# A change to a kernel

A Trainium2 kernel in raw Bass. Each change is traced through the code before it is run; then its result is given, and at the end why.

## The inputs

From the reference program:

~~~python
kernel_name = 'mk_macaron_d2_jaxref_r8_3252b5'
~~~

The reference program's inputs, by name, type and shape:

~~~text
L0_attn_x: float32 [16, 256, 128]
L0_attn_w_qkv: float32 [384, 128]
L0_attn_w_gated: float32 [128, 128]
L0_attn_w_proj: float32 [128, 128]
L0_attn_gn_weight: float32 [128]
L0_attn_gn_bias: float32 [128]
L0_ffn_rW1: float32 [128, 512]
L0_ffn_rb1: float32 [512]
L0_ffn_rW2: float32 [512, 512]
L0_ffn_rb2: float32 [512]
L0_ffn_rW3: float32 [512, 8]
L0_ffn_rb3: float32 [8]
L0_ffn_eW1: float32 [8, 128, 512]
L0_ffn_eb1: float32 [8, 512]
L0_ffn_eW2: float32 [8, 512, 128]
L0_ffn_eb2: float32 [8, 128]
L1_attn_w_qkv: float32 [384, 128]
L1_attn_w_proj: float32 [128, 128]
L1_attn_b_proj: float32 [128]
L1_ffn_wq: float32 [128, 128]
L1_ffn_wk: float32 [128, 128]
L1_ffn_wv: float32 [128, 128]
L1_ffn_wp: float32 [128, 128]
L1_ffn_wo: float32 [128, 128]
L1_ffn_ln1_g: float32 [128]
L1_ffn_ln1_b: float32 [128]
L1_ffn_ln2_g: float32 [128]
L1_ffn_ln2_b: float32 [128]
L1_ffn_sel_w: float32 [128, 32]
L1_ffn_keys: float32 [32, 128, 128]
L1_ffn_values: float32 [32, 128, 128]
~~~

## The kernel

This version passes the check below. Parts that the changes do not touch are left out, as marked.

~~~python
from contextlib import ExitStack
import numpy as np
import concourse.bass as bass
from concourse import mybir
F32 = mybir.dt.float32
F32R = mybir.dt.float32r
BF16 = mybir.dt.bfloat16
U32 = mybir.dt.uint32
I32 = mybir.dt.int32
ALU = mybir.AluOpType
ACT = mybir.ActivationFunctionType
AX = mybir.AxisListType
P = 128
B, T, C = 16, 256, 128
TT = T // P
H, HD = 16, 8
QUAD = 4
E0, HID, CAP = 8, 512, 40
# ... lines 19 to 25 stand in the diff
REGION = E1 * SHARE + E1 * P
EPS = 1e-5
SLOTS = 6
ROWS = 96
KROWS = ROWS + 3 * H // 2
# ... lines 31 to 42 left out
class Pool_:
# ... lines 44 to 50 left out
    def sb(self, name, shape, dt=F32):
        return self.ctx.enter_context(self.nc.sbuf_tensor(f"{self.tag}_{name}", shape, dt))
    def ps(self, name, shape, dt=F32):
        return self.ctx.enter_context(self.nc.psum_tensor(f"{self.tag}_{name}", shape, dt))
    def sem(self, name):
        self.sems.append(self.nc.alloc_semaphore(f"{self.tag}_{name}"))
        return self.sems[-1]
def is_first(s, at=0):
# ... lines 59 to 61 left out
def before(item, n=1):
# ... lines 63 to 65 left out
def routed_ffn(nc, tag, x_sb, k, w):
    G, GT, NB = B // 2, 4, 4
# ... lines 68 to 71 left out
    W = GT * P
    HR, KR = 4, 3
    x_g = x_sb[:, :, :].rearrange("p (g t) c -> p g t c", t=GT)
    with ExitStack() as ctx:
# ... lines 76 to 79 left out
        xt = a.sb("xt", [P, W])
# ... lines 81 to 99 left out
        for s in range(G + 3):
            group, q, e = s - 1, (s - 2) // 2, 4 * (s % 2)
            route, given, expert, closed = s < G, 0 <= group < G, 2 <= s < G + 2, s >= 4 and s % 2 == 0
# ... lines 103 to 135 left out
        def ring(name):
            taken = a.sem(f"{name}_taken")
            names = {item for item, _ in orders[name]}
            return Bench(a.ps(name, [P, 2, 512]), a.sem(f"{name}_filled"), {item: taken for item in names}, orders[name])
        ra, rv, ea, ev = ring("ra"), ring("rv"), ring("ea"), ring("ev")
        ra_taken, rv_taken, ea_taken, ev_taken = ra.emptied["x"], rv.emptied["h1"], ea.emptied["slots"], ev.emptied["slots"]
        (ln_stats, ln_aggr, ln_veps, ln_rstd, xn_ready, top_ready, lg_ready, ex_ready, den_step, sc_ready, best_step,
         mask_step, off_ready, d_ready, g_ready, padded, xt_ready, h1_ready, zeroed, ks_zeroed) = [a.sem(n) for n in (
             "ln_stats ln_aggr ln_veps ln_rstd xn_ready top_ready lg_ready ex_ready den_step sc_ready best_step "
             "mask_step off_ready d_ready g_ready padded xt_ready h1_ready zeroed ks_zeroed").split()]
        zero, zero_set, zero_in = a.sb("zero", [P, FILL * C]), a.sem("zero_set"), a.sem("zero_in")
# ... lines 147 to 162 left out
        def _(pe):
# ... lines 164 to 234 left out
            def count(g):
# ... lines 236 to 308 left out
            for s in range(G + 3):
                group, q, e = s - 1, (s - 2) // 2, 4 * (s % 2)
                route, given, expert, closed = s < G, 0 <= group < G, 2 <= s < G + 2, s >= 4 and s % 2 == 0
# ... lines 312 to 385 left out
        def _(act):
# ... lines 387 to 450 left out
            for s in range(G + 3):
                group, q, e = s - 1, (s - 2) // 2, 4 * (s % 2)
                route, given, expert, closed = s < G, 0 <= group < G, 2 <= s < G + 2, s >= 4 and s % 2 == 0
# ... lines 454 to 510 left out
        def _(dve):
# ... lines 512 to 584 left out
                nc.vector.tensor_tensor(pos[:, :, :], rv.bank("count", g)[:, 0:GT * E0].rearrange("p (t e) -> p t e", t=GT),
                                        off[:, :, :], ALU.add).then_inc(rv_taken, 1)
# ... lines 587 to 642 left out
            for s in range(G + 3):
                group, q, e = s - 1, (s - 2) // 2, 4 * (s % 2)
                route, given, expert, closed = s < G, 0 <= group < G, 2 <= s < G + 2, s >= 4 and s % 2 == 0
# ... lines 646 to 841 left out
def retention(nc, tag, x_sb, k, io):
# ... lines 843 to 845 left out
    with ExitStack() as ctx:
# ... lines 847 to 852 left out
        xn, xt = a.sb("xn", [P, TT, C]), a.sb("xt", [P, T])
        qp, kp = a.sb("qp", [P, 2, T]), a.sb("kp", [P, 2, T])
        qk, rest = a.sb("qk", [P, 2, T]), a.sb("rest", [P, 2, T])
        parts = a.sb("parts", [P, 2, 3, 2, T], BF16)
        qs, ks = k.qs, k.ks
        scratch = nc.dram_tensor(f"{tag}_scratch", (2, 2, 6, P, T), BF16, kind="Internal").ap()
# ... lines 859 to 866 left out
        y_ps = a.ps("y", [P, 2, 512])
# ... lines 868 to 908 left out
        def _(pe):
# ... lines 910 to 930 left out
            def values(i, r):
# ... lines 932 to 1243 left out
def positions_weights(nc, a, io, w):
# ... lines 1245 to 1249 left out
    scratch = nc.dram_tensor("wp_scratch", (6, P, C), BF16, kind="Internal").ap()
# ... lines 1251 to 1259 left out
        for first, run in RUNS:
# ... lines 1261 to 1265 left out
    def split(dve):
        dve.wait_ge(w.wp_loaded, 16)
        nc.vector.tensor_copy(w.wp_parts[:, 0, :, :], w.wp[:, :, :]).then_inc(w.wp_split, 1)
        dve.wait_ge(w.wp_split, 1)
        nc.vector.tensor_tensor(w.wp_rest[:, :, :], w.wp[:, :, :], w.wp_parts[:, 0, :, :], ALU.subtract)\
            .then_inc(w.wp_split, 1)
        dve.wait_ge(w.wp_split, 2)
        nc.vector.tensor_copy(w.wp_parts[:, 1, :, :], w.wp_rest[:, :, :]).then_inc(w.wp_split, 1)
        dve.wait_ge(w.wp_split, 3)
        nc.vector.tensor_tensor(w.wp_parts[:, 2, :, :], w.wp_rest[:, :, :], w.wp_parts[:, 1, :, :], ALU.subtract)\
            .then_inc(w.wp_split, 1)
# ... lines 1277 to 1279 left out
        opening = Opening(nc, Pool_(nc, ctx, f"{tag}o"), k, w, io, None if out is None else w.room[:, 20:20 + 2 * TT, :])
# ... lines 1281 to 1287 left out
class Forerun:
    COUNT = 2
    QK, REST = (14, 27), (17, 29)
    def __init__(self, nc, a, tag, x_sb, k, io, room):
# ... lines 1292 to 1303 left out
        self.xn, self.xt = part(T).rearrange("p (t c) -> p t c", c=C), part(T)
        self.qk, self.rest = [part(2 * T).rearrange("p (u t) -> p u t", t=T) for _ in range(2)]
        self.parts = part(3 * T).bitcast(BF16).rearrange("p (n u t) -> p n u t", n=3, t=T)
        self.scratch = nc.dram_tensor(f"{tag}_scratch", (2, 2, 6, P, T), BF16, kind="Internal").ap()
# ... lines 1308 to 1351 left out
    def scalar(self, act, e, bank):
        nc = self.nc
        for i in range(self.COUNT):
            if e == 8 + 12 * i:
                act.wait_ge(self.filled, 3 * i + 1)
                nc.scalar.activation(self.xt[:, :], bank[:, 0:T], ACT.Copy).then_inc(self.taken, 1)
            if e == 11 + 12 * i:
                act.wait_ge(self.filled, 3 * i + 2)
                nc.scalar.activation(self.v[:, i, :], bank[:, 0:T], ACT.Copy).then_inc(self.taken, 1)
            if e == self.QK[i]:
                act.wait_ge(self.filled, 3 * i + 3)
                if i:
                    act.wait_ge(self.bounced, i * BOUNCED)
                    act.wait_ge(self.parts_ready, i)
                nc.scalar.activation(self.parts[:, 0, :, :], bank.rearrange("p (u t) -> p u t", u=2), ACT.Copy)
                nc.scalar.activation(self.qk[:, :, :].rearrange("p u t -> p (u t)"), bank, ACT.Copy).then_inc(self.taken, 1)
# ... lines 1368 to 1411 left out
def plain_attention(nc, tag, x_sb, k, io, begun, lead, room):
# ... lines 1413 to 1415 left out
    HALF = H // 2
# ... lines 1417 to 1419 left out
    with ExitStack() as ctx:
# ... lines 1421 to 1423 left out
        xn, xt = a.sb("xn", [P, TT, C]), a.sb("xt", [P, T])
        qk, rest = a.sb("qk", [P, 2, T]), a.sb("rest", [P, 2, T])
        parts = a.sb("parts", [P, 2, 3, 2, T], BF16)
        MADE = begun.COUNT
        q3, k3 = a.sb("q3", [KROWS, H, T], BF16), a.sb("k3", [KROWS, H, T], BF16)
        scratch = begun.scratch
# ... lines 1430 to 1436 left out
        y_sb, rz, yn, ynt = a.sb("y_sb", [P, 2, T]), a.sb("rz", [P, 2, 2 * QUAD, 2]), a.sb("yn", [P, TT, C]), a.sb("ynt", [P, T])
        ob = a.sb("ob", [P, TT, C])
        sr, st = a.ps("sr", [P, SB, 512]), a.ps("st", [P, PB, 512])
        y_ps = a.ps("y", [P, 512])
# ... lines 1441 to 1465 left out
        def at(s, n, slot, first=0):
# ... lines 1467 to 1517 left out
        def _(pe):
# ... lines 1519 to 1548 left out
            def values(i, r):
# ... lines 1550 to 1831 left out
        def _(pool):
# ... lines 1833 to 1843 left out
            def split_maxima(i, half):
# ... lines 1845 to 1849 left out
                first, second, third = (mf[:, half, :, n * HALF:(n + 1) * HALF] for n in range(3))
# ... lines 1851 to 1912 left out
class Lead:
    def __init__(self, nc, a, tag, x_sb, k, w, io):
# ... lines 1915 to 1922 left out
        self.xn, self.xt = a.sb("xn", [P, TT, C]), a.sb("xt", [P, T])
        self.qk, self.rest = a.sb("qk", [P, 2, T]), a.sb("rest", [P, 2, T])
        self.parts = a.sb("parts", [P, 2, 3, 2, T], BF16)
        self.vm = a.sb("vm", [P, 2, TT, QUAD, C])
        self.scratch = nc.dram_tensor(f"{tag}_scratch", (2, 2, 6, P, T), BF16, kind="Internal").ap()
# ... lines 1928 to 1947 left out
    def read(self, sp, i):
        sp.wait_ge(self.bounced, (i + 1) * BOUNCED)
        for u, dst in enumerate((self.k.qs, self.k.ks)):
            sp.dma_start(dst[0:USED, self.buffer(i), :, :].rearrange("s h t -> s (h t)"),
                         self.scratch[i % 2, u].rearrange("n (d h) t -> (n d) (h t)", h=H)).then_inc(self.stacked, 16)
# ... lines 1953 to 1956 left out
    def clear(self, dve):
# ... lines 1958 to 1961 left out
        nc.vector.tensor_tensor(self.pe_lo[:, :], self.yn[:, :], self.pe_hi[:, :], ALU.subtract).then_inc(self.pe_split, 1)
# ... lines 1963 to 1973 left out
    def root(self, pool, i):
# ... lines 1975 to 1982 left out
        nc.gpsimd.tensor_tensor(self.minus[:, :], self.mv[:, :, 0], k.minus_one[:, 0:TT], ALU.mult).then_inc(self.ln_minus, 1)
# ... lines 1984 to 2037 left out
    def second_part(self, act, i):
        act.wait_ge(self.rest1, i + 1)
        self.nc.scalar.activation(self.parts[:, i % 2, 1, :, :], self.rest[:, :, :], ACT.Copy).then_inc(self.part2, 1)
    def third_part(self, eng, i):
        eng.wait_ge(self.part2, i + 1)
        eng.tensor_tensor(self.parts[:, i % 2, 2, :, :], self.rest[:, :, :], self.parts[:, i % 2, 1, :, :],
                                     ALU.subtract).then_inc(self.parts_ready, 1)
class Opening:
# ... lines 2046 to 2048 left out
    def __init__(self, nc, a, k, w, io, last=None):
# ... lines 2050 to 2053 left out
        self.gates = [room[:, 16 + n, :].rearrange("p (n e) -> p n e", e=E1) for n in range(groups)]
# ... lines 2055 to 2065 left out
        self.place, self.at = a.sb("place", [P, TT, E1]), a.sb("at", [P, TT, TOPK])
        self.over, self.count = a.sb("over", [E1, SHARE // P]), a.sb("count", [E1, 1])
        self.spread, self.ends = a.sb("spread", [E1, P], BF16), a.sb("ends", [E1, 2 * E1], BF16)
        self.passed, self.width = a.sb("passed", [P, E1]), a.sb("width", [P, E1])
        self.pair, self.table = a.sb("pair", [P, 2]), a.sb("table", [1, 2 * P], I32)
        self.spare = a.sb("spare", [P, 2])
        (self.s1_stats, self.s1_aggr, self.s1_veps, self.s1_rstd, self.s1_minus, self.s1_shift, self.x2_ready, self.gate_step,
         self.mask_ready, self.counted, self.sums_ready, self.place_step, self.row_ready, self.table_step, self.table_turn,
         self.table_ready, self.fetched, self.gates_ready) = [a.sem(n) for n in (
             "s1_stats s1_aggr s1_veps s1_rstd s1_minus s1_shift x2_ready gate_step mask_ready counted sums_ready place_step row_ready "
             "table_step table_turn table_ready fetched gates_ready").split()]
        self.sent = [a.sem(f"sent{n}") for n in range(self.X2B)]
# ... lines 2078 to 2080 left out
    def root(self, pool, i):
# ... lines 2082 to 2089 left out
        nc.gpsimd.tensor_tensor(self.veps[:, :], self.mv[:, :, 0], self.rstd[:, :], ALU.mult).then_inc(self.s1_minus, 1)
        pool.wait_ge(self.s1_minus, i + 1)
        nc.gpsimd.tensor_tensor(self.nb[:, :], self.veps[:, :], k.minus_one[:, 0:TT], ALU.mult).then_inc(self.s1_shift, 1)
    def normal(self, act, i):
        act.wait_ge(self.s1_shift, i + 1)
        if i >= self.X2B:
            act.wait_ge(self.sent[i % self.X2B], len(range(i % self.X2B, min(i, SENT), self.X2B)) * self.DISPATCHED)
# ... lines 2097 to 2116 left out
    def take_selection(self, act, i, bank):
        if i:
            act.wait_ge(self.gate_step, (i - 1) * self.STEPS + (4 if i - 1 < SENT else self.STEPS))
# ... lines 2120 to 2138 left out
    def gate_kept(self, dve, i):
        dve.wait_ge(self.gate_step, i * self.STEPS + 5)
        half, first = (i - SENT) // TT, (i - SENT) % TT * TT
# ... lines 2142 to 2144 left out
        dve.sem_inc(self.gates_ready, 1)
# ... lines 2146 to 2213 left out
    def sort_counts(self, pe, bank):
        pe.wait_ge(self.sums_ready, SENT)
# ... lines 2216 to 2221 left out
    def sort_tiles(self, dve):
        self.nc.vector.tensor_reduce(self.count[:, :], self.over[:, :], AX.X, ALU.add).then_inc(self.table_step, 1)
    def sort_spread(self, dve):
        dve.wait_ge(self.table_step, 1)
        self.nc.vector.tensor_copy(self.spread[:, :], self.count[:, :].to_broadcast([E1, P])).then_inc(self.table_step, 1)
# ... lines 2227 to 2232 left out
    def sort_first(self, dve):
        self.nc.vector.tensor_tensor(self.width[:, :], self.width[:, :], self.passed[:, :], ALU.mult).then_inc(self.table_step, 1)
# ... lines 2235 to 2249 left out
def relative_attention(nc, tag, x_sb, k, io, w, opening, lead=None):
    x_b = x_sb[:, :, :].rearrange("p (b t) c -> p b t c", t=TT)
    NR, RRS, AHEAD, RAW = 16, 8, 5, 4
    SB, TURN = 2, 2
    VALUES = TURN + 5
    with ExitStack() as ctx:
        a = Pool_(nc, ctx, tag)
        led, lead = lead is not None, lead or Lead(nc, a, f"{tag}l", x_sb, k, w, io)
        xt, src, vm, yn, turn, pe_hi, pe_lo, wo = (lead.xt, lead.src, lead.vm, lead.yn, lead.turn, lead.pe_hi, lead.pe_lo, lead.wo)
# ... lines 2259 to 2264 left out
        rz, rz8, rzb = a.sb("rz", [P, TT, H]), a.sb("rz8", [P, TT, H, HD]), a.sb("rzb", [P, T])
        tmp = w.room[:, 0:2 * 2 * TT, :].rearrange("p (n u t) c -> p n u (t c)", n=2, u=2)
        rr = a.sb("rr", [P, RAW, T])
        rr_hi, rr_lo = a.sb("rr_hi", [P, RRS, T], F32R), a.sb("rr_lo", [P, RRS, T], F32R)
        s1, stats3, mv3 = opening.s1, opening.stats, opening.mv
        sr = Ring(a.ps("sr", [P, SB, 512]), a.sem("sr_filled"), a.sem("sr_emptied"), NR, SB)
        tr = [Ring(a.ps(f"tr{e}", [P, 1, 512]), a.sem(f"tr{e}_filled"), a.sem(f"tr{e}_emptied"), NR // 2, 1)
              for e in range(2)]
        y_ps = a.ps("y", [P, 512])
        desk = Desk(a.ps("desk", [P, 1, 512]), a.sem("desk_filled"), a.sem("desk_emptied"),
                    [("count", 5, SENT), ("counts", B, 1), ("table", B + 1, 1), ("rz", 3, B), ("v", 1, B), ("o", 3, B),
                     ("ends", B, 1), ("xt", 0, B), ("qk", 0, B), ("x2t", 3, B),
                     ("sel", 3, B)], 1)
        AT = {"xt": 8, "qk": 10, "x2t": 12, "sel": 14, "src": 11, "ln": 3}
        ur = Ring(a.ps("ur", [P, 2, 512]), a.sem("ur_filled"), a.sem("ur_emptied"), H, 2)
        nm_ready, av_done, rz_ready, rz8_ready, yn_ready, rr_ready, rr_hi_ready, rr_lo_ready, rr_lo_fourth = [a.sem(n) for n in (
            "nm_ready av_done rz_ready rz8_ready yn_ready rr_ready rr_hi_ready rr_lo_ready rr_lo_fourth").split()]
        s1_stats, s1_aggr, s1_shift, x2_ready = opening.s1_stats, opening.s1_aggr, opening.s1_shift, opening.x2_ready
        block = ctx.enter_context(nc.Block())
# ... lines 2284 to 2290 left out
        def relating(it, n, ahead=AHEAD):
# ... lines 2292 to 2298 left out
        def kept(e):
# ... lines 2300 to 2326 left out
        def _(pe):
# ... lines 2328 to 2367 left out
            def values(b, r):
# ... lines 2369 to 2379 left out
            def small(it, n):
# ... lines 2381 to 2400 left out
                if n == AT["qk"] and b:
                    lead.project_heads(pe, b[0], fill(it, "qk")).then_inc(desk.filled, 1)
                if n == AT["x2t"] and e and kept(e):
                    opening.turn_tokens(pe, e[0], fill(it, "x2t")).then_inc(desk.filled, 1)
                if n == AT["sel"] and e and kept(e):
                    opening.select(pe, e[0], fill(it, "sel")).then_inc(desk.filled, 1)
                if n == 0 and placed(it) is not None:
                    opening.count_tokens(pe, placed(it), fill(it, "count")).then_inc(desk.filled, 1)
                if it[0] == B and n == 0:
                    opening.sort_counts(pe, fill(it, "counts")).then_inc(desk.filled, 1)
                if it[0] == B and n == 8:
                    opening.sort_ends(pe, fill(it, "ends")).then_inc(desk.filled, 1)
                if it[0] == B + 1 and n == 0:
                    opening.sort_turn(pe, fill(it, "table")).then_inc(desk.filled, 1)
            def related(it, n):
                b, hs = relating(it, n)
                if b is not None:
                    relate(b, hs)
            def step(it):
                if attend(it) and is_first(attend(it)[0]):
# ... lines 2421 to 2447 left out
        def _(act):
# ... lines 2449 to 2468 left out
            def small(it, n):
# ... lines 2470 to 2490 left out
                if n == AT["qk"] and b:
                    lead.take_heads(act, b[0], taken(it, "qk")).then_inc(desk.emptied, 1)
                if n == AT["x2t"] and e and kept(e):
                    opening.take_tokens(act, e[0], taken(it, "x2t")).then_inc(desk.emptied, 1)
                if n == AT["sel"] and e and kept(e):
                    opening.take_selection(act, e[0], taken(it, "sel")).then_inc(desk.emptied, 1)
            def round_terms(b, hs):
# ... lines 2498 to 2500 left out
                nc.scalar.activation(rr_hi[:, hs % RRS, :], rr[:, hs % RAW, :], ACT.Copy).then_inc(rr_hi_ready, 1)
# ... lines 2502 to 2517 left out
        def _(dve):
# ... lines 2519 to 2524 left out
            def rotate(b, hs):
# ... lines 2526 to 2528 left out
                nc.vector.tensor_tensor(tmp[:, hs % 2, :, :], ur.bank(b, hs).rearrange("p (u t) -> p u t", u=2),
                                        turn[:, :, :], ALU.mult).then_inc(ur.emptied, 1)
            GATES = {5: opening.gate_inverse, 6: opening.gate_best, 9: opening.gate_index, 10: opening.gate_number, 12: opening.gate_one,
# ... lines 2532 to 2535 left out
            def small(it, n):
                b, p, e = new(it), prep(it), finish(it)
                if n == 1 and placed(it) is not None:
                    dve.wait_ge(desk.filled, desk.nth(it, "count"))
                    opening.place_tokens(dve, placed(it), desk.bank(it, "count")).then_inc(desk.emptied, 1)
                if b and n == 13:
                    dve.wait_ge(desk.emptied, desk.done(it, "qk"))
# ... lines 2543 to 2548 left out
                if i is not None:
                    if n == 6:
                        dve.wait_ge(desk.emptied, desk.done(it, "count"))
                    if n in PLACES:
                        PLACES[n](dve, i)
                if n in GATES and 0 <= it[0] - 4 < SENT:
                    GATES[n](dve, it[0] - 4)
                if n in KEPT and SENT <= it[0] - 4 < B - 1:
                    KEPT[n](dve, it[0] - 4)
                if it[0] == B and n == 1:
                    dve.wait_ge(desk.filled, desk.nth(it, "counts"))
                    opening.sort_over(dve, desk.bank(it, "counts")).then_inc(desk.emptied, 1)
                if it[0] == B and n == 3:
                    dve.wait_ge(desk.emptied, desk.done(it, "counts"))
                    opening.sort_tiles(dve)
                if it[0] == B and n == 4:
                    opening.sort_spread(dve)
                if it[0] == B and n == 9:
                    dve.wait_ge(desk.filled, desk.nth(it, "ends"))
                    opening.sort_passed(dve, desk.bank(it, "ends")).then_inc(desk.emptied, 1)
                if it[0] == B and n == 11:
                    dve.wait_ge(desk.emptied, desk.done(it, "ends"))
                    opening.sort_first(dve)
                if it[0] == B and n == 12:
                    opening.sort_rows(dve)
                if it[0] == B + 1 and n == 1:
                    dve.wait_ge(desk.filled, desk.nth(it, "table"))
                    opening.sort_table(dve, desk.bank(it, "table")).then_inc(desk.emptied, 1)
                    dve.wait_ge(desk.emptied, desk.done(it, "table"))
                    dve.sem_inc(opening.table_ready, 1)
                if e:
                    i, par = e
                    if n == 1:
                        dve.wait_ge(sr.emptied, sr.done(e, NR - 1))
                        nc.vector.reciprocal(rz[:, :, :], zs[:, par, :, :]).then_inc(rz_ready, 1)
                        dve.wait_ge(rz_ready, i + 1)
                        nc.vector.tensor_copy(rz8[:, :, :, :], rz[:, :, :].unsqueeze(3).to_broadcast([P, TT, H, HD]))\
                            .then_inc(rz8_ready, 1)
                    if n == VALUES - 3:
                        dve.wait_ge(av_done, (i + 1) * QUAD)
                        dve.wait_ge(desk.emptied, desk.done(it, "rz"))
                        nc.vector.tensor_tensor(yn[:, :], y_ps[:, 0:T], rzb[:, :], ALU.mult).then_inc(yn_ready, 1)
# ... lines 2591 to 2680 left out
def mixture(nc, tag, x_sb, k, w, opening, then=None, out=None):
    AHEAD, GB = 8, 8
    ROUNDS = TILES // QUARTET
    XB, YB, W = 8, 6, QUARTET * P
    LATE, SPLIT, LAG = B - 1, 3, 4
    NT = SENT * TT
# ... lines 2687 to 2718 stand in the diff
                eng.wait_ge(opening.sent[n], len(range(n, batches, opening.X2B)) * opening.DISPATCHED)
        def registers(eng, name, r, part):
            held = [eng.alloc_register(f"{tag}_{name}{r}_{n}") for n in range(QUARTET)]
            eng.load(held, opening.table[0:1, part * P + r * QUARTET:part * P + (r + 1) * QUARTET])
# ... lines 2723 to 2725 left out
        def _(sp):
            rows = {}
            def load(r):
                if r == 0:
                    sp.wait_ge(opening.table_ready, 1)
                    all_sent(sp, SENT)
# ... lines 2732 to 2735 left out
                    sp.dma_start(xr[:, r % XB, n, :], w.slots[bass.ds(rows[r][n], P), :]).then_inc(x_in[r % XB], 16)
            def store(r):
                sp.wait_ge(y_ready, r + 1)
                for n in range(SPLIT, QUARTET):
# ... lines 2740 to 2755 stand in the diff
            def store_mixed(g):
                sp.wait_ge(mixed, (g + 1) * GROUP * TOPK)
                store_tokens(g * GROUP)
            for r in range(ROUNDS + AHEAD):
                if r < ROUNDS:
# ... lines 2761 to 2791 stand in the diff
            def turn_x(r):
                pe.wait_ge(x_in[r % XB], 16 * QUARTET * (r // XB + 1))
                if r:
                    pe.wait_ge(xt_ready, r)
                for n in range(QUARTET):
                    mm = nc.tensor.transpose(x_ps[:, n * P:(n + 1) * P], xr[:, r % XB, n, :], k.ident)
                mm.then_inc(x_turned, 1)
            def hidden(r):
# ... lines 2800 to 2802 left out
                for n in range(QUARTET):
                    mm = nc.tensor.matmul(h_ps[:, n * P:(n + 1) * P], xt[:, r % 2, n * P:(n + 1) * P],
# ... lines 2805 to 2813 left out
            def output(r):
# ... lines 2815 to 2817 left out
                for n in range(QUARTET):
                    mm = nc.tensor.matmul(y_ps[:, n * P:(n + 1) * P], ht[:, r % 2, n * P:(n + 1) * P],
                                          values[:, bass.ds(experts[r][n], P)], start=True, stop=True)
                mm.then_inc(y_made, 1)
            def late(r):
                if r == 1:
                    opening.turn_tokens(pe, LATE, side[:, :]).then_inc(side_filled, 1)
                if r == 4:
                    pe.wait_ge(side_taken, TURN)
# ... lines 2827 to 2837 stand in the diff
                    pe.wait_ge(kept_ready, n - HB + 1)
                nc.tensor.matmul(kept_ps[n % HB], keys[:, e * P:(e + 1) * P], opening.x2d[g], start=True, stop=True)\
                    .then_inc(kept_made, 1)
# ... lines 2841 to 2849 stand in the diff
                if g:
                    pe.wait_ge(finished, g)
                for t in range(GROUP):
                    mm = nc.tensor.transpose(t_ps[:, t * P:(t + 1) * P], yt[:, t * P:(t + 1) * P], k.ident)
                mm.then_inc(sum_turned, 1)
            keys, values = [opening.kv[:, n, :, :].rearrange("p e c -> p (e c)") for n in range(2)]
            for r in range(ROUNDS + 3):
                if r < ROUNDS:
                    if r == 0:
                        pe.wait_ge(opening.table_ready, 1)
                    experts[r] = registers(nc.tensor, "expert", r, 1)
                    turn_x(r)
                if 0 <= r - 1 < ROUNDS:
                    hidden(r - 1)
                if 0 <= r - 2 < ROUNDS:
                    turn_h(r - 2)
                if r >= 3:
# ... lines 2867 to 2875 stand in the diff
                    turn_sums(n // E1 - 1)
                if then is not None and N - E1 <= n < N:
                    then.tensor(pe, n % E1, h_ps[:, :])
            turn_sums(GROUPS - 1)
        @block.scalar
        def _(act):
            def take_x(r):
# ... lines 2883 to 2885 left out
                nc.scalar.activation(xt[:, r % 2, :], x_ps[:, :], ACT.Identity, scale=w.ln[:, 2:3], bias=w.ln[:, 3:4]).then_inc(xt_ready, 1)
# ... lines 2887 to 2892 left out
            for r in range(ROUNDS + LAG):
                if r < ROUNDS:
# ... lines 2895 to 2897 left out
                if r == 1:
                    act.wait_ge(side_filled, TURN)
                    opening.take_tokens(act, LATE, side[:, :]).then_inc(side_taken, 1)
                if r == 4:
                    act.wait_ge(side_filled, SELECT)
# ... lines 2903 to 2917 stand in the diff
                dve.wait_ge(h_made, r + 1)
                if r >= 2:
                    dve.wait_ge(h_turned, r - 1)
                nc.vector.tensor_scalar(h[:, r % 2, :], h_ps[:, :], 0.0, None, ALU.max).then_inc(h_ready, 1)
            def take_y(r):
# ... lines 2923 to 2925 left out
                nc.vector.tensor_copy(y[:, r % YB, :, :].rearrange("p n c -> p (n c)"), y_ps[:, :]).then_inc(y_ready, 1)
# ... lines 2927 to 2931 left out
            def mix(i):
                for c in range(TOPK):
                    for t in range(TT):
# ... lines 2935 to 2937 left out
                        if c:
                            dve.wait_ge(mixed, i * TT * TOPK + (c - 1) * TT + t + 1)
                        nc.vector.scalar_tensor_tensor(x_t[:, n, :], back[:, n % GB, c, :], opening.half[:, n, c:c + 1], x_t[:, n, :],
                                                       ALU.mult, ALU.add).then_inc(mixed, 1)
            def late(r):
                if r == 4:
                    dve.wait_ge(side_taken, SELECT)
                    opening.gate_sum(dve, LATE)
# ... lines 2946 to 2960 stand in the diff
                nc.vector.scalar_tensor_tensor(x_t[:, first:first + GROUP, :], t_ps[:, :].rearrange("p (t c) -> p t c", c=C), 0.5,
                                               x_t[:, first:first + GROUP, :], ALU.mult, ALU.add).then_inc(finished, 1)
            for r in range(ROUNDS + 3):
                if 0 <= r - 1 < ROUNDS:
                    take_hidden(r - 1)
                if 0 <= r - 2 < ROUNDS:
# ... lines 2967 to 2970 left out
            for n in range(N):
                weigh(n)
                if n % E1 == OUT_LAG + 5 and n >= E1:
# ... lines 2974 to 2976 left out
                if then is not None and n >= N - E1:
                    if n == N - E1:
                        dve.wait_ge(mixed, then.COUNT * TT * TOPK)
# ... lines 2980 to 2983 left out
            residual(GROUPS - 1)
        @block.gpsimd
        def _(pool):
            def fetch(n):
                if n >= GB:
                    pool.wait_ge(mixed, ((n - GB) // TT + 1) * TT * TOPK)
                for c in range(TOPK):
                    nc.gpsimd.indirect_dma_start(back[:, n % GB, c, :], None, w.slots,
                                                 bass.IndirectOffsetOnAxis(ap=opening.row[:, n, c:c + 1], axis=0)).then_inc(fetched[n % GB], 16)
            opening.root(pool, LATE)
            for n in range(YB):
# ... lines 2995 to 3002 stand in the diff
class Weights:
    pass
def constants(nc, a, cst):
    k = Constants()
    table = a.sb("table", [P, cst.shape[1]])
# ... lines 3008 to 3010 left out
    k.ident = table[:, 0:P]
    k.iota40 = table[:, 2 * P:2 * P + CAP]
    k.iota8 = table[:, 2 * P + CAP:2 * P + CAP + E0]
    k.iota32 = table[:, 2 * P + CAP + E0:2 * P + CAP + E0 + E1]
    k.gather = table[:, 2 * P + CAP + E0 + E1:2 * P + CAP + 2 * E0 + E1]
    at = 2 * P + CAP + 2 * E0 + E1
    k.offset, k.start = table[:, at:at + E1], table[:, at + E1:at + E1 + 1]
# ... lines 3018 to 3023 stand in the diff
    k.loaded, k.loaded_count = a.sem("loaded"), 6
    k.x_first, k.x_rest = a.sem("x_first"), a.sem("x_rest")
    k.qs, k.ks = a.sb("qs", [P, 2, H, T], BF16), a.sb("ks", [KROWS, 2, H, T], BF16)
    return k
def load_x(nc, k, x, x_sb, w):
    with ExitStack() as ctx:
        a = Pool_(nc, ctx, "load")
        table_in = a.sem("table_in")
        x_t, first = x.rearrange("b (t p) c -> p (b t) c", p=P), 4
        def load_rest(sp):
            sp.dma_start(x_sb[:, first:, :], x_t[:, first:, :]).then_inc(k.x_rest, 16)
# ... lines 3035 to 3037 left out
        def _(sp):
            sp.dma_start(k.table[:, :], k.source).then_inc(table_in, 16)
            sp.dma_start(x_sb[:, 0:first, :], x_t[:, 0:first, :]).then_inc(k.x_first, 16)
            w.load_layer1(sp)
        @block.vector
        def _(dve):
# ... lines 3044 to 3048 left out
            nc.vector.tensor_copy(k.tri_bf, k.table[:, P:2 * P]).then_inc(k.loaded, 1)
            dve.sem_inc(k.loaded, 1)
def layer0_weights(nc, a, io, w):
# ... lines 3052 to 3054 left out
    w.rw3_in, w.rw3, w.rw3_ready = a.sb("rw3_in", [P, KH, E0]), a.sb("rw3", [P, KH, 32]), a.sem("rw3_ready")
# ... lines 3056 to 3062 left out
    w.router_hi_ready, w.router_lo_ready = a.sem("router_hi_ready"), a.sem("router_lo_ready")
    w.layer1_loaded, w.layer1_count = a.sem("layer1_loaded"), 16 * 2
    w.router_loaded, w.router_count = a.sem("router_loaded"), 16 * 4
    w.experts_loaded, w.experts_count = a.sem("experts_loaded"), 16 * 4
# ... lines 3067 to 3082 left out
def program(nc, io, stages=(1, 2, 3, 4, 5, 6)):
    with ExitStack() as ctx:
# ... lines 3085 to 3101 left out
        with ExitStack() as early:
# ... lines 3103 to 3106 left out
            relative_ffn(nc, "f4", x_sb, k, w, io, then=begun)
            relative_ffn(nc, "f6", x_sb, k, w, io, lambda lead, room: plain_attention(nc, "a5", x_sb, k, io, begun, lead, room),
                         out=io["out"])
def shape_tables():
    i = np.arange(P)
    cst = np.concatenate([np.eye(P), (i[:, None] < i[None, :]).astype(float), np.tile(np.arange(CAP), (P, 1)),
                          np.tile(np.arange(E0), (P, 1)), np.tile(np.arange(E1), (P, 1)),
# ... lines 3114 to 3120 stand in the diff
    sign = np.tile([-1.0, 1.0], HD // 2)[None, :]
    rope = np.stack([np.cos(freq) * scale, np.sin(freq) * scale * sign, np.cos(freq) / scale,
                     np.sin(freq) / scale * sign])
    gamma = (1.0 - 2.0 ** (-5.0 - np.arange(H)))[None, :, None, None]
    power = (np.arange(T) - T // 2)[None, None, None, :]
    rope = np.repeat(rope.transpose(2, 0, 1), H, 0).reshape(HD, H, 4, T)
    rope = np.concatenate([rope[:, :, 0:2] * gamma ** power * HD ** -0.5, rope[:, :, 2:4] * gamma ** -power], 2).reshape(P, 4, T)
    causal = (i[:, None] <= i[None, :]).astype(float)
    group = np.kron(np.eye(H), np.full((HD, HD), 1.0 / HD))
    w = 1.0 / 10000.0 ** (np.arange(0, C, 2) / C)
    ang = w[:, None] * np.arange(T)[None, :]
    pe = np.concatenate([np.sin(ang), np.cos(ang)], 0)
# ... lines 3133 to 3174 left out
~~~

## The check

Each version is built for the chip and then run in the instruction-level simulator with its race detector on. The run must end, and the outputs must be finite and agree with the reference within bounds. A version can fail by a data race, a semaphore race, a deadlock, NaN or inf, wrong values, a read of memory that it has not written, or a refusal by the build. The simulator fills memory that was never written with NaN and refuses most reads of bytes that still belong to an earlier tile. The race detector takes semaphore waits and drains, with what follows from them, as order. Queue order serves between TensorE's matmuls and transposes, except in the row-tile case below; on another engine it does not order a compute instruction's write after an earlier compute instruction's read, whatever the distance. It also counts as data races, when nothing orders them, two engines on one PSUM bank and 32-partition quadrant, reads included; two matmuls from different row tiles of one tiling mode into one bank and quadrant; and two Pool instructions in which different Q7 cores both read or both write the same 16 partitions, the cores being counted from each operand's start partition. A wait on an engine's compute instruction covers its earlier compute instructions. Most reads of SBUF or PSUM bytes last written under another tensor's name are refused, padding included.

## Change 1, to the kernel above

~~~diff
--- before.py
+++ after.py
@@ -19,7 +19,8 @@
 KH = HID // P
 E1, TOPK = 32, 4
 FILL = 8
-SENT = 10
+SENT = 12
+PARTS = 3
 SHARE = SENT * T
 TILES = SHARE * TOPK // P + E1
 QUARTET = 4
@@ -2687,32 +2688,33 @@
     GROUP = W // P
     GROUPS = (B * TT - NT) // GROUP
     N = GROUPS * E1
-    LOADED, LB, HB, OUT_LAG = 4, 2, 3, 2
+    HB, KB, OUT_LAG = 2, 3, 2
     with ExitStack() as ctx:
         a = Pool_(nc, ctx, tag)
         a.sems, opening.a.sems = opening.a.sems, []
         xr, y = a.sb("xr", [P, XB, QUARTET, C]), a.sb("y", [P, YB, QUARTET, C])
         xt, h, ht = a.sb("xt", [P, 2, W]), a.sb("h", [P, 2, W]), a.sb("ht", [P, 2, W])
         back = a.sb("back", [P, GB, TOPK, C])
-        gt, gate = a.sb("gt", [E1, GROUPS, W]), a.sb("gate", [P, LB, LOADED, W])
-        kept, yt = a.sb("kept", [P, HB, W]), a.sb("yt", [P, W])
-        scratch = nc.dram_tensor(f"{tag}_gates", (GROUPS, E1, W), F32, kind="Internal").ap()
+        gt, expert = a.sb("gt", [PARTS * E1, GROUPS, W], BF16), a.sb("expert", [PARTS * E1, E1], BF16)
+        high, middle = a.sb("high", [P, GROUP, E1], BF16), a.sb("middle", [P, GROUP, E1], BF16)
+        rest, parts = a.sb("rest", [P, GROUP, E1]), a.sb("parts", [P, GROUPS, GROUP, PARTS * E1])
+        kept, gate, yt = a.sb("kept", [P, KB, W]), a.sb("gate", [P, KB, W]), a.sb("yt", [P, W])
         x_ps, h_ps, t_ps, y_ps = [a.ps(n, [P, 512]) for n in ("x_ps", "h_ps", "t_ps", "y_ps")]
         side, first = a.ps("side", [P, 512]), a.ps("first", [P, 512])
         spare = a.ps("spare", [P, 2, 512])
-        kept_ps, sum_ps = [spare[:, 0, :], spare[:, 1, :], x_ps[:, :]], [first[:, :], y_ps[:, :], first[:, :]]
+        kept_ps, gate_ps, sum_ps = [spare[:, 0, :], spare[:, 1, :]], [x_ps[:, :], side[:, :]], [first[:, :], y_ps[:, :]]
         (x_turned, xt_ready, h_made, h_ready, h_turned, ht_ready, y_made, y_ready, side_filled, side_taken, mixed,
-         gt_stored, kept_made, kept_ready, kept_used, sum_ready, sum_turned, finished, stored) = [a.sem(n) for n in (
+         gate_split, gate_made, gate_ready, kept_made, kept_ready, kept_used, sum_ready, sum_turned, finished, stored) = [a.sem(n) for n in (
             "x_turned xt_ready h_made h_ready h_turned ht_ready y_made y_ready side_filled side_taken "
-            "mixed gt_stored kept_made kept_ready kept_used sum_ready sum_turned finished stored").split()]
+            "mixed gate_split gate_made gate_ready kept_made kept_ready kept_used sum_ready sum_turned finished stored").split()]
         x_in = [a.sem(f"x_in{n}") for n in range(XB)]
         y_out = [a.sem(f"y_out{n}") for n in range(YB)]
-        gate_in = [a.sem(f"gate_in{n}") for n in range(LB)]
         fetched = [a.sem(f"fetched{n}") for n in range(GB)]
         block = ctx.enter_context(nc.Block())
         TURN, SELECT, GATES = 1, 2, 3
-        TURNS = {7: 0, 10: 1, 13: 2}
-        MIXED = [8 * i + 12 for i in range(SENT)]
+        TURNS = {9: 0, 12: 1}
+        SPLITS = {6: 0, 8: 1}
+        MIXED = [11 * i // 2 + 9 for i in range(SENT)]
         x_t = x_sb[:, :, :]
         def all_sent(eng, batches):
             for n in range(opening.X2B):
@@ -2740,16 +2742,6 @@
                     sp.dma_start(w.slots[bass.ds(rows[r][n], P), :], y[:, r % YB, n, :]).then_inc(y_out[r % YB], 16)
             if then is not None:
                 then.load(sp)
-            def store_gates(g):
-                sp.wait_ge(side_taken, GATES + g)
-                sp.dma_start(scratch[g], gt[:, g, :]).then_inc(gt_stored, 16)
-            def load_gates(q):
-                g, e = divmod(q * LOADED, E1)
-                if e == 0:
-                    sp.wait_ge(gt_stored, 16 * (g + 1))
-                if q >= LB:
-                    sp.wait_ge(kept_ready, (q - LB + 1) * LOADED)
-                sp.dma_start(gate[:, q % LB, :, :], scratch[g, e:e + LOADED, :].partition_broadcast(P)).then_inc(gate_in[q % LB], 16)
             def store_tokens(first):
                 sp.dma_start(out.rearrange("b (t p) c -> p (b t) c", p=P)[:, first:first + GROUP, :], x_t[:, first:first + GROUP, :])\
                     .then_inc(stored, 16)
@@ -2761,31 +2753,21 @@
                     load(r)
                 if r >= AHEAD:
                     store(r - AHEAD)
-                if r - AHEAD in TURNS:
-                    store_gates(TURNS[r - AHEAD])
-                if r == ROUNDS + 1:
-                    for q in range(LB):
-                        load_gates(q)
             for n in range(YB):
                 sp.wait_ge(y_out[n], 16 * QUARTET * len(range(n, ROUNDS, YB)))
-            for q in range(LB, N // LOADED):
-                load_gates(q)
-                if out is not None and q >= 10 and q % 4 == 2:
-                    store_mixed((q - 10) // 4)
-                if out is not None and q in (14, 22):
-                    sp.wait_ge(finished, q // 8)
-                    store_tokens(NT + (q // 8 - 1) * GROUP)
             if then is not None:
                 then.write(sp, 0)
                 then.finish(sp)
             if out is not None:
-                for g in range(4, NT // GROUP):
+                for g in range(3):
+                    store_mixed(g)
+                sp.wait_ge(finished, 1)
+                store_tokens(NT)
+                for g in range(3, NT // GROUP):
                     store_mixed(g)
                 sp.wait_ge(finished, GROUPS)
-                store_tokens(NT + (GROUPS - 1) * GROUP)
+                store_tokens(NT + GROUP)
                 sp.wait_ge(stored, 16 * (B * TT // GROUP))
-            for n in range(LB):
-                sp.wait_ge(gate_in[n], 16 * (N // LOADED // LB))
         @block.tensor
         def _(pe):
             experts = {}
@@ -2827,11 +2809,17 @@
                     opening.select(pe, LATE, side[:, :]).then_inc(side_filled, 1)
                 if r in TURNS:
                     g = TURNS[r]
-                    pe.wait_ge(opening.gates_ready, (g + 1) * GROUP // TT)
+                    pe.wait_ge(gate_split, 4 * (g + 1))
                     pe.wait_ge(side_taken, SELECT + g)
                     for t in range(GROUP):
-                        mm = nc.tensor.transpose(side[0:E1, t * P:(t + 1) * P], opening.gates[g][:, t, :], k.ident)
+                        mm = nc.tensor.transpose(side[0:PARTS * E1, t * P:(t + 1) * P], parts[:, g, t, :], k.ident)
                     mm.then_inc(side_filled, 1)
+            def spread(n):
+                g, e = divmod(n, E1)
+                if n >= HB:
+                    pe.wait_ge(gate_ready, n - HB + 1)
+                nc.tensor.matmul(gate_ps[n % HB], expert[:, e:e + 1].to_broadcast([PARTS * E1, P]), gt[:, g, :], start=True, stop=True)\
+                    .then_inc(gate_made, 1)
             def keep(n):
                 g, e = divmod(n, E1)
                 if n >= HB:
@@ -2841,9 +2829,7 @@
             def add(n):
                 g, e = divmod(n, E1)
                 pe.wait_ge(kept_ready, n + 1)
-                if e == 0 and g >= 2:
-                    pe.wait_ge(sum_ready, g - 1)
-                nc.tensor.matmul(sum_ps[g], values[:, e * P:(e + 1) * P], kept[:, n % HB, :], start=(e == 0), stop=(e == E1 - 1))\
+                nc.tensor.matmul(sum_ps[g], values[:, e * P:(e + 1) * P], kept[:, n % KB, :], start=(e == 0), stop=(e == E1 - 1))\
                     .then_inc(kept_used, 1)
             def turn_sums(g):
                 pe.wait_ge(sum_ready, g + 1)
@@ -2867,9 +2853,13 @@
                     output(r - 3)
                 late(r)
             pe.wait_ge(y_ready, ROUNDS)
+            pe.wait_ge(side_taken, SELECT + GROUPS)
+            spread(0)
             for n in range(N + OUT_LAG):
                 if n < N:
                     keep(n)
+                if n + 1 < N:
+                    spread(n + 1)
                 if n >= OUT_LAG:
                     add(n - OUT_LAG)
                 if n % E1 == OUT_LAG + 3 and n >= E1:
@@ -2903,15 +2893,24 @@
                     opening.take_selection(act, LATE, side[:, :]).then_inc(side_taken, 1)
                 if r in TURNS:
                     act.wait_ge(side_filled, GATES + TURNS[r])
-                    nc.scalar.activation(gt[:, TURNS[r], :], side[0:E1, :], ACT.Copy).then_inc(side_taken, 1)
-            for g in range(GROUPS):
-                if then is not None and g == GROUPS - 1:
-                    for e in range(E1):
-                        then.scalar(act, e, h_ps[:, :])
+                    nc.scalar.activation(gt[:, TURNS[r], :], side[0:PARTS * E1, :], ACT.Copy).then_inc(side_taken, 1)
+            def take_gate(n):
+                act.wait_ge(gate_made, n + 1)
+                if n >= KB:
+                    act.wait_ge(kept_ready, n - KB + 1)
+                nc.scalar.activation(gate[:, n % KB, :], gate_ps[n % HB], ACT.Copy).then_inc(gate_ready, 1)
+            def take_sum(g):
                 act.wait_ge(kept_used, (g + 1) * E1)
                 if g:
                     act.wait_ge(sum_turned, g)
                 nc.scalar.activation(yt[:, :], sum_ps[g], ACT.Copy).then_inc(sum_ready, 1)
+            for n in range(N):
+                take_gate(n)
+                if n >= E1 and n % E1 == OUT_LAG:
+                    take_sum(n // E1 - 1)
+                if then is not None and n >= N - E1:
+                    then.scalar(act, n % E1, h_ps[:, :])
+            take_sum(GROUPS - 1)
         @block.vector
         def _(dve):
             def take_hidden(r):
@@ -2946,15 +2945,29 @@
                 steps = {5: (opening.gate_inverse, opening.gate_best), 6: (opening.gate_left,), 7: (opening.gate_kept,)}
                 for step in steps.get(r, ()):
                     step(dve, LATE)
+                if r in SPLITS:
+                    split(SPLITS[r])
+                if r == 0:
+                    nc.vector.tensor_copy(expert[:, :], k.expert)
+            def split(g):
+                dve.wait_ge(opening.gates_ready, (g + 1) * GROUP // TT)
+                nc.vector.tensor_copy(high[:, :, :], opening.gates[g]).then_inc(gate_split, 1)
+                dve.wait_ge(gate_split, 4 * g + 1)
+                nc.vector.tensor_copy(parts[:, g, :, 0:E1], high[:, :, :])
+                nc.vector.tensor_tensor(rest[:, :, :], opening.gates[g], high[:, :, :], ALU.subtract).then_inc(gate_split, 1)
+                dve.wait_ge(gate_split, 4 * g + 2)
+                nc.vector.tensor_copy(middle[:, :, :], rest[:, :, :]).then_inc(gate_split, 1)
+                dve.wait_ge(gate_split, 4 * g + 3)
+                nc.vector.tensor_copy(parts[:, g, :, E1:2 * E1], middle[:, :, :])
+                nc.vector.tensor_tensor(parts[:, g, :, 2 * E1:3 * E1], rest[:, :, :], middle[:, :, :], ALU.subtract).then_inc(gate_split, 1)
+                dve.wait_ge(gate_split, 4 * g + 4)
             def weigh(n):
-                q = n // LOADED
                 dve.wait_ge(kept_made, n + 1)
-                if n % LOADED == 0:
-                    dve.wait_ge(gate_in[q % LB], 16 * (q // LB + 1))
-                if n >= HB:
-                    dve.wait_ge(kept_used, n - HB + 1)
-                nc.vector.scalar_tensor_tensor(kept[:, n % HB, :], kept_ps[n % HB], 0.0, gate[:, q % LB, n % LOADED, :], ALU.max,
-                                               ALU.mult).then_inc(kept_ready, 1)
+                dve.wait_ge(gate_ready, n + 1)
+                if n >= KB:
+                    dve.wait_ge(kept_used, n - KB + 1)
+                nc.vector.scalar_tensor_tensor(kept[:, n % KB, :], kept_ps[n % HB], 0.0, gate[:, n % KB, :], ALU.max, ALU.mult)\
+                    .then_inc(kept_ready, 1)
             def residual(g):
                 first = NT + g * GROUP
                 dve.wait_ge(sum_turned, g + 1)
@@ -2995,8 +3008,8 @@
                 pool.wait_ge(y_out[n], 16 * QUARTET * len(range(n, ROUNDS, YB)))
             for n in range(NT):
                 fetch(n)
-                if then is not None and n in (NT - 4, NT - 2):
-                    for e in range(0, 8) if n == NT - 4 else range(8, E1):
+                if then is not None and n in (13, 17):
+                    for e in range(0, 8) if n == 13 else range(8, E1):
                         then.gpsimd(pool, e)
 class Constants:
     pass
@@ -3018,6 +3031,7 @@
     k.whole = table[:, at + E1 + 1:at + E1 + 1 + SHARE // P]
     k.ends = table[0:E1, at + E1 + 1 + SHARE // P:at + 3 * E1 + 1 + SHARE // P]
     k.rank = table[:, at + 3 * E1 + 1 + SHARE // P:at + 3 * E1 + 2 + SHARE // P]
+    k.expert = table[0:PARTS * E1, at + 3 * E1 + 2 + SHARE // P:at + 4 * E1 + 2 + SHARE // P]
     k.tri_bf, k.ones_bf = bf[:, 0:P], bf[:, P:2 * P]
     k.eps, k.minus_half, k.minus_one = half[:, 0:8], half[:, 8:16], half[:, 16:24]
     k.table, k.bf, k.half, k.source = table, bf, half, cst
@@ -3114,7 +3128,8 @@
                           (i[:, None] % 32 == np.arange(E0)[None, :]).astype(float),
                           np.tile(np.arange(E1) * SHARE, (P, 1)), P * i[:, None],
                           np.tile(P * np.arange(SHARE // P), (P, 1)),
-                          np.concatenate([np.triu(np.ones((E1, E1))), np.eye(E1)], 1)[i % E1], i[:, None]], 1)
+                          np.concatenate([np.triu(np.ones((E1, E1))), np.eye(E1)], 1)[i % E1], i[:, None],
+                          (i[:, None] % E1 == np.arange(E1)[None, :]).astype(float)], 1)
     half = np.arange(0, HD, 2)
     freq = np.repeat(1.0 / 10000.0 ** (half / HD), 2)[None, :] * np.arange(T)[:, None]
     scale = np.repeat((half + 0.4 * HD) / (1.4 * HD), 2)[None, :] ** ((np.arange(T) - T // 2) / 512.0)[:, None]
~~~

### Trace

1. Hunks in order.
- SENT goes 10→12 and PARTS=3 is new. SHARE, TILES, the desk orders and `table` follow.
- mixture: `gate`, `gt` and `scratch` are replaced by `gt` (bf16), `expert`, `high`, `middle`, `rest`, `parts` and `gate` of KB=3. `kept` has 3 slots. Banks: `gate_ps` = x_ps, side; `kept_ps` = spare; `sum_ps` = first, y_ps. New semaphores are gate_split, gate_made and gate_ready. TURNS, SPLITS and MIXED change.
- SP: gate store/load leaves and the token stores are reordered.
- PE: transposes of `parts`, `spread`, `add` with KB, a new wait, and interleaving.
- ACT: `take_gate`, `take_sum`, and `then.scalar` inside the n loop.
- DVE: `split`, the expert copy, `weigh`.
- Pool: `then.gpsimd` after fetches 13 and 17.
- Constants: `k.expert` and one more table block.

2. Sizes. SHARE=12*256=3072, TILES=3072*4/128+32=128, ROUNDS=32. The register load for r=31, part 1 reads columns 128+124 to 256 of `table [1, 2*P]`, which is exactly the end. Used tiles are at most 96+31=127. NT=24, GROUPS=(32-24)/4=2, N=64.

3. Table columns. The old list ends with rank at at+3*E1+1+24, and the new block of 32 follows at at+3*E1+2+24. Both sides agree. The value is 1 where i%32==e, so rows e, 32+e and 64+e select the three parts. `k.expert` takes 96 partitions.

4. Space. The old mixture buffers here are 16384+6144+4096+2048=28672 B. The new ones are 2048+64+256+256+512+3072+6144+6144+2048=20544 B. The footprint shrinks, and the table grows by only 136 B. PSUM still has x, h, t, y, side, first and two spare banks: eight.

5. `split(0)` at r=6 waits gates_ready 2 (batches 12 and 13). `split(1)` at r=8 waits 4, the last increment coming from gate_kept(LATE) at r=7. Is `high` overwritten under a read? Increment 1 follows the high write. The parts copy and the subtraction read it, and increment 2 sits on the later instruction. The wait for 4*g+2 covers both, since a wait on an engine's compute instruction covers its earlier compute instructions. `middle` and `rest` close likewise at 4*g+4, before split(1) begins. The read-after-write pairs have waits at 4*g+1, +2 and +3.

6. Operands. `parts` is fp32, so the transpose is fp32 into fp32 PSUM, [128,96] → `side[0:96, ...]`. ACT narrows it to bf16 `gt`. High and middle are bf16 values, and the remainder after two bf16 roundings fits eight bits, so nothing of size is lost. `spread` multiplies bf16 by bf16, K=96, 512 columns: one bank. The stationary column has step 0, inside the range the Trainium skill's TensorE page gives for fast weight load. `expert` is written by DVE at r=0 without an increment; PE's wait for gate_split 4 at r=9 covers it. The call of DVE's `late(0)` stands in left-out lines.

7. Side bank. side_filled runs 1 (r=1), 2 (r=4), 3 (r=9), 4 (r=12). ACT waits GATES+g = 3, 4. PE waits side_taken 2 and 3, then `SELECT + GROUPS` = 4 before the loop. So `gt` is written and side is free when spread(1) writes it. x_ps and y_ps are free through y_ready 32.

8. Loop. Trip 0: spread(0) → x_ps, keep(0), spread(1) → side. Trip 1: spread(2) waits gate_ready 1, that is take_gate(0). Keep(2) waits kept_ready 1. Take_gate(3) waits kept_ready 1 before reusing slot 0. Weigh(3) waits kept_used 1, given by add(0) in trip 2. Trip 33: spread(34) needs gate_ready 33, and add(31) gives kept_used 32. ACT then runs take_gate(34) and take_sum(0). PE needs sum_ready 1 only at n=37. Last trips: n=63 issues no spread, add(62) and add(63) follow at 64 and 65, and take_sum(1) waits kept_used 64. No cycle. Every bank pair is held by these waits.

9. ACT now interleaves `then.scalar(e)`. After take_gate(n) the PE can reach trip n+1, so fills made by `then.tensor` at e+1 or earlier are available when ACT waits. The scalar steps at e=8, 11 and 14 want fills 1, 2 and 3. The matching PE steps are left out, so nothing is claimed beyond that.

10. Pool blocking. After fetch 13 it runs e 0..7; batches 0..6 are already fetched, and batch 7 is mixed at 47 (e=15). After fetch 17 it runs e 8..31; batch 9 is wanted at n=58, e=26. In the passing version the same part had to finish before batch 9 at n=84, which is e=20. The new place gives more slack. Fetch(17) needs mixed 40, meaning batch 4, at n=31.

11. MIXED = 9, 14, 20, 25, 31, 36, 42, 47, 53, 58, 64, 69. The loop has n up to 63, so 64 and 69 lie outside. Are batches 10 and 11 mixed? If only a test inside the loop served MIXED, `store_mixed(5)` would wait for mixed 96 with 80 given. The lines that use MIXED are left out, including four directly before `residual(GROUPS - 1)` that could hold a tail. Printed lines do not decide it, so this stays a real doubt.

12. Desk. ("count", 5, 12) spans iterations 5..16, so batch 11 shares iteration 16 with "counts". PE fills count, then counts, both at n=0, matching the list order. DVE at n=1 places tokens first, emptying the single bank, and then takes counts. `sort_counts` waits sums_ready 12, and its producer for batch 11 is left out. If it came at n=6 there would be a stall. Kept batches 12..14 keep their slots.

13. SP stores for out: groups 0..2, tokens 24, groups 3..5, tokens 28, eight stores, matching 16*8. All removed gt_stored and gate_in waits went with their DMAs.

14. Weighing. The new dataflow, arithmetic and bank sharing close on printed waits. The riskiest new access is spread's write of `side` and x_ps, closed by `pe.wait_ge(side_taken, SELECT + GROUPS)` and the y_ready wait. What remains is the MIXED tail and the sums_ready producer, both on unseen lines; a hang would be the form of failure there. The forecast is a pass, with moderate confidence.

Verdict before the run: it passes the check (chance of passing: 66 in 100).

### Result

The version deadlocked.

~~~text
DeadlockException: Deadlock detected!
simulate(): machine quiescent with 7 timeline(s) still parked — deadlock:
  Core 0: DVE waits for PE, PE waits for ACT, ACT waits for DVE.
  Core 0: DVE is stuck at I-21646 (EventSemaphore, just before kernel.py:2530): f4a_ur_filled (Sem171) is 229 and must be >= 230. PE I-16069 (Matmult, kernel.py:2341) would add 1, but comes 3 instructions after I-16065, where PE is stuck; 26 more instructions would add to it.
  Core 0: PE is stuck at I-16065 (EventSemaphore, just before kernel.py:2217): f4a_desk_emptied (Sem170) is 111 and must be >= 112. ACT I-19221 (Activation, kernel.py:2454) would add 1, but comes 15 instructions after I-19199, where ACT is stuck; 14 more instructions would add to it.
  Core 0: ACT is stuck at I-19199 (EventSemaphore, just before kernel.py:2467): f4a_nm_ready (Sem173) is 224 and must be >= 225. DVE I-21649 (TensorReduce, kernel.py:2524) would add 1, but comes 2 instructions after I-21646, where DVE is stuck; 31 more instructions would add to it.
  Core 0: PL is stuck at I-23771 (TensorTensor, kernel.py:2652): f4a_ur_emptied (Sem172) is 231 and must be >= 232. DVE I-21647 (TensorTensor, kernel.py:2530) would add 1, but comes 1 instruction after I-21646, where DVE is stuck; 26 more instructions would add to it.
  Core 0: SP is stuck at I-10760 (DMACopy, kernel.py:821): f4a_parts_ready (Sem159) is 15 and must be >= 16. DVE I-21660 (TensorTensor, kernel.py:2044) would add 1, but comes 8 instructions after I-21646, where DVE is stuck.
~~~

## Trying a fix

With SENT=12, ("count", 5, SENT) reaches iteration 16, where ("counts", B, 1) also stands. PE fills both at n == 0 in one bank. It stops before line 2217, desk_emptied 111 of 112. By desk order DVE's place_tokens at n == 1 must empty "count"; the ACT adder named is a later one. DVE is stuck earlier at ur_filled 230, batch 14, head 5, which PE's related supplies three instructions later; ACT needs DVE's nm_ready 225. The repair must put a whole iteration between last count and totals, likely needed for sums_ready too. Moving counts and ends to B + 1, table to B + 2, with every DVE step, does that. MIXED has the same slip: 64 and 69 lie outside N = 64, likely never mixed.

~~~diff
--- before.py
+++ after.py
@@ -2274,6 +2274,6 @@
         y_ps = a.ps("y", [P, 512])
         desk = Desk(a.ps("desk", [P, 1, 512]), a.sem("desk_filled"), a.sem("desk_emptied"),
-                    [("count", 5, SENT), ("counts", B, 1), ("table", B + 1, 1), ("rz", 3, B), ("v", 1, B), ("o", 3, B),
-                     ("ends", B, 1), ("xt", 0, B), ("qk", 0, B), ("x2t", 3, B),
+                    [("count", 5, SENT), ("counts", B + 1, 1), ("table", B + 2, 1), ("rz", 3, B), ("v", 1, B), ("o", 3, B),
+                     ("ends", B + 1, 1), ("xt", 0, B), ("qk", 0, B), ("x2t", 3, B),
                      ("sel", 3, B)], 1)
         AT = {"xt": 8, "qk": 10, "x2t": 12, "sel": 14, "src": 11, "ln": 3}
@@ -2408,9 +2408,9 @@
                 if n == 0 and placed(it) is not None:
                     opening.count_tokens(pe, placed(it), fill(it, "count")).then_inc(desk.filled, 1)
-                if it[0] == B and n == 0:
+                if it[0] == B + 1 and n == 0:
                     opening.sort_counts(pe, fill(it, "counts")).then_inc(desk.filled, 1)
-                if it[0] == B and n == 8:
+                if it[0] == B + 1 and n == 8:
                     opening.sort_ends(pe, fill(it, "ends")).then_inc(desk.filled, 1)
-                if it[0] == B + 1 and n == 0:
+                if it[0] == B + 2 and n == 0:
                     opening.sort_turn(pe, fill(it, "table")).then_inc(desk.filled, 1)
             def related(it, n):
@@ -2557,21 +2557,21 @@
                 if n in KEPT and SENT <= it[0] - 4 < B - 1:
                     KEPT[n](dve, it[0] - 4)
-                if it[0] == B and n == 1:
+                if it[0] == B + 1 and n == 1:
                     dve.wait_ge(desk.filled, desk.nth(it, "counts"))
                     opening.sort_over(dve, desk.bank(it, "counts")).then_inc(desk.emptied, 1)
-                if it[0] == B and n == 3:
+                if it[0] == B + 1 and n == 3:
                     dve.wait_ge(desk.emptied, desk.done(it, "counts"))
                     opening.sort_tiles(dve)
-                if it[0] == B and n == 4:
+                if it[0] == B + 1 and n == 4:
                     opening.sort_spread(dve)
-                if it[0] == B and n == 9:
+                if it[0] == B + 1 and n == 9:
                     dve.wait_ge(desk.filled, desk.nth(it, "ends"))
                     opening.sort_passed(dve, desk.bank(it, "ends")).then_inc(desk.emptied, 1)
-                if it[0] == B and n == 11:
+                if it[0] == B + 1 and n == 11:
                     dve.wait_ge(desk.emptied, desk.done(it, "ends"))
                     opening.sort_first(dve)
-                if it[0] == B and n == 12:
+                if it[0] == B + 1 and n == 12:
                     opening.sort_rows(dve)
-                if it[0] == B + 1 and n == 1:
+                if it[0] == B + 2 and n == 1:
                     dve.wait_ge(desk.filled, desk.nth(it, "table"))
                     opening.sort_table(dve, desk.bank(it, "table")).then_inc(desk.emptied, 1)
@@ -2715,5 +2715,5 @@
         TURNS = {9: 0, 12: 1}
         SPLITS = {6: 0, 8: 1}
-        MIXED = [11 * i // 2 + 9 for i in range(SENT)]
+        MIXED = [min(11 * i // 2 + 9, N + 1 - 2 * (SENT - i)) for i in range(SENT)]
         x_t = x_sb[:, :, :]
         def all_sent(eng, batches):
~~~

At iteration 17 the last count is long emptied, so PE reaches related and the circle opens. Iteration 18 exists, since rz with lag 3 covers it, and has n 0 and 1. MIXED keeps its first ten places and ends 61, 63, inside the loop and behind Pool's forerun. The risks are a left-out line tied to iteration B, a shortened last iteration, and the mixture's new dataflow, which the deadlock kept from running. A pass is somewhat more likely than not. Chance of passing: 66 in 100.

The patched version passed the check.

The pass confirms the move on the simulator; the patched version was not run on a chip. It cures the cycle and keeps the change; the totals and table come one iteration later. "must put a whole iteration" goes too far: for the `desk_emptied` wait DVE only has to reach the emptying first. The MIXED edit guessed at left-out lines. The try calls 64 and 69 "the same slip", but they have nothing to do with the desk, and neither run shows whether that hunk was needed. The need for `sums_ready` stays a guess.

## Why change 1 failed

The rule is in the order of issue: `desk` has one bank, so a second fill in one PE step needs an emptying by DVE that depends on nothing PE issues later. With SENT=10 the last count stood in iteration 14, two before the totals, and this protected the passing kernel. The waits are real semaphore waits between in-order streams, so a chip would hang too (not run).

The trace in hindsight. Step 12 went wrong. It saw that batch 11 "shares iteration 16 with "counts"", then took it that DVE at n=1 empties the single bank. It assumed that DVE can reach n == 1 while PE is held at n == 0. The printed conditions `if n == 0 and placed(it) is not None` and `if it[0] == B and n == 0`, with the wait on the `ur` ring before DVE's `rotate`, called for a trace of PE's next `relate` against DVE's.

Its other doubt, `sums_ready` for batch 11, stays unproved: PE was not reported on that semaphore. The move by an iteration gives that producer more time as well.

Step 11's doubt about 64 and 69 in MIXED is not settled either: the first run stopped before the mixture, and the patched version changes those places. Step 14 then ranked these two unseen places as what remained and left out the one-bank desk.

Step 4 also miscounted, without effect on the result. With SENT=10 there were three groups, so the old `gt` took 6144 B and the old buffers 30720 B, not 28672. The table grows by 144 B, not 136: 32 new columns, and 4 more in the block of `SHARE // P` columns. The footprint still shrinks.

To carry over. When a constant lengthens one item's range on a single-bank ring, find the iterations it newly shares with another item. If two fills fall in one step of the producer, check that the consumer can empty the first without anything the producer issues after the second.
